# A change to a kernel

A Trainium2 kernel in raw Bass. Each change is traced through the code before it is run; then its result is given, and at the end why.

## The kernel

This version passes the check below.

~~~python
from contextlib import ExitStack
import concourse.bass as bass
from concourse import mybir
F32 = mybir.dt.float32
F32R = mybir.dt.float32r
ALU = mybir.AluOpType
ACT = mybir.ActivationFunctionType
P = 128
EPS = 1e-5
DMA = 16
PACK = {}
_at = 0
for _name, _n in (("g1", 1), ("b1", 1), ("g2", 1), ("b2", 1), ("conv_w", 8), ("conv_b", 2),
                  ("dt_b", 2), ("D", 2), ("ffn_b1", 4), ("A_log", 32)):
    PACK[_name] = (_at, _at + _n)
    _at += _n
PACKED = _at
def build(nc, x, packed, win, xproj, dtproj, wout, w1, w2, ffn_b2, wg, wu, wd, out):
    B, L, DM = x.shape
    NE, _, FF = wg.shape
    NS = 16
    TOK = 512
    NCH = B * L // TOK
    NJ = TOK // P
    NB = TOK // L
    DI = win.shape[1] // 2
    NT = DI // P
    TAPS = 4
    FT = FF // P
    UNITS = NE * FT
    FFT = w1.shape[1] // P
    SLOTS = UNITS
    SWITCH = 20
    DA_RING, W_RING, GU_RING, SG_RING, HM_RING = 8, 2, 2, 2, 8
    BURST = 4
    POOL_ADDS = (1, 3, 5, 7, 9, 11, 13)
    BURST_AT = (4, 12, 20, 28)
    assert SLOTS == 2 * NS and DM == P and DA_RING == 2 * BURST
    BC = 2 * NS
    DTR = dtproj.shape[0]
    DT0 = 2 * BC
    XP = DT0 + DTR
    x_view = x.rearrange("(c b) (h p) d -> c p (b h) d", b=NB, p=P)
    out_view = out.rearrange("(c b) (h p) d -> c p (b h) d", b=NB, p=P)
    with ExitStack() as ctx:
        def sb(name, shape, dt=F32):
            return ctx.enter_context(nc.sbuf_tensor(name, shape, dt))
        def ps(name, shape):
            return ctx.enter_context(nc.psum_tensor(name, shape, F32))
        def sem(name):
            return ctx.enter_context(nc.semaphore(name))
        par = sb("par", [P, PACKED])
        a_neg = sb("a_neg", [P, NT, NS])
        win_sb = sb("win_sb", [P, 2 * DI])
        xproj_sb = sb("xproj_sb", [P, NT, XP])
        dtproj_sb = sb("dtproj_sb", [XP, DI])
        wout_sb = sb("wout_sb", [P, NT, DM])
        w1_sb = sb("w1_sb", [P, FFT * P])
        w2_sb = sb("w2_sb", [P, FFT, DM])
        b2_rows = sb("b2_rows", [P, DM])
        wg_hi = sb("wg_hi", [P, NE, FF], F32R)
        wg_lo = sb("wg_lo", [P, NE, FF], F32R)
        wu_hi = sb("wu_hi", [P, NE, FF], F32R)
        wu_lo = sb("wu_lo", [P, NE, FF], F32R)
        wd_sb = sb("wd_sb", [P, NE, FT, DM])
        ident = sb("ident", [P, P])
        ident_r = sb("ident_r", [P, P], F32R)
        pick = sb("pick", [2 * BC, BC])
        pick_r = sb("pick_r", [2 * BC, BC], F32R)
        minus_half = sb("minus_half", [P, NJ])
        one = sb("one", [P, 1])
        xf = sb("xf", [P, NJ, DM])
        xn1_hT = sb("xn1_hT", [P, TOK])
        xn1 = xn1_hT[:, :].rearrange("p (j d) -> p j d", d=DM)
        hT = xn1_hT
        xnT = sb("xnT", [P, TOK])
        xi = sb("xi", [P, NT, NB, L + TAPS - 1])
        xc = sb("xc", [P, NT, TOK])
        bcdt = sb("bcdt", [XP, TOK])
        sp_relu = sb("sp_relu", [P, NT, TOK])
        sz = sb("sz", [P, NT, TOK])
        bc = sb("bc", [2 * BC, TOK], F32R)
        bc_late = sb("bc_late", [2 * BC, TOK], F32R)
        dt = sb("dt", [P, NT, TOK])
        u = sb("u", [P, NT, TOK])
        b_rep = sb("b_rep", [P, 2, TOK])
        dA = sb("dA", [P, DA_RING, NT, NB, L])
        w = sb("w", [P, W_RING, NT, TOK])
        h = sb("h", [P, NT, TOK])
        y = sb("y", [P, NT, TOK])
        xb = sb("xb", [P, NJ, DM])
        x1 = sb("x1", [P, NJ, DM])
        xn2 = sb("xn2", [P, NJ, DM])
        fh = sb("fh", [P, FFT, TOK])
        sp_exp = fh[:, 0:NT, :]
        sp_log = fh[:, NT:2 * NT, :]
        y2 = fh[:, 0:NT, :]
        x_hi = sb("x_hi", [P, TOK], F32R)
        x_lo = sb("x_lo", [P, TOK], F32R)
        sg = sb("sg", [P, SG_RING, TOK])
        hm = sb("hm", [P, HM_RING, TOK])
        yT = xn2[:, :, :].rearrange("p j d -> p (j d)")
        w_stage = hm[:, :, :].rearrange("p (r e) f -> p r e f", e=2)
        res = sb("res", [P, NJ, DM])
        stats = sb("stats", [P, 4, NJ, 6])
        mv = sb("mv", [P, 4, NJ, 2])
        ve = sb("ve", [P, 4, NJ])
        rstd = sb("rstd", [P, 4, NJ])
        ps_g = ps("ps_g", [P, GU_RING, TOK])
        ps_u = ps("ps_u", [P, GU_RING, TOK])
        ps_y = ps("ps_y", [P, TOK])
        ps_b = ps("ps_b", [P, TOK])
        ps_c = ps("ps_c", [P, TOK])
        ps_m = ps("ps_m", [P, TOK])
        def col(name, k=0):
            return par[:, PACK[name][0] + k:PACK[name][0] + k + 1]
        par_loaded, small_loaded, wd_loaded = sem("par_loaded"), sem("small_loaded"), sem("wd_loaded")
        stage_loaded = [sem(f"stage_loaded{r}") for r in range(HM_RING // 2)]
        stage_hi, stage_lo = sem("stage_hi"), sem("stage_lo")
        ident_steps, consts_made, halves_made, a_exp, a_made = sem("ident_steps"), sem("consts_made"), sem("halves_made"), sem("a_exp"), sem("a_made")
        ring_zeroed, pads_zeroed = sem("ring_zeroed"), sem("pads_zeroed")
        xf_loaded, xb_loaded, stored = sem("xf_loaded"), sem("xb_loaded"), sem("stored")
        ln_steps = [sem(f"ln_steps{k}") for k in range(4)]
        ln_var = [sem(f"ln_var{k}") for k in range(4)]
        ln_rstd = [sem(f"ln_rstd{k}") for k in range(4)]
        ln_done = [sem(f"ln_done{k}") for k in range(4)]
        aggr_held = sem("aggr_held")
        m_full, m_free = sem("m_full"), sem("m_free")
        xi_ready = sem("xi_ready")
        conv_taps = sem("conv_taps")
        xc_ready = sem("xc_ready")
        sp_abs = sem("sp_abs")
        sp_exps = sem("sp_exps")
        sp_logs = sem("sp_logs")
        sp_rest = sem("sp_rest")
        sp_round = sem("sp_round")
        dt_ready, u_ready = sem("dt_ready"), sem("u_ready")
        bc_hi, bc_lo, bc_kept = sem("bc_hi"), sem("bc_lo"), sem("bc_kept")
        b_spread, c_spread, b_copied = sem("b_spread"), sem("c_spread"), sem("b_copied")
        dA_ready, w_ready = sem("dA_ready"), sem("w_ready")
        scanned, read_out, y_added = sem("scanned"), sem("read_out"), sem("y_added")
        y_begun = sem("y_begun")
        y2_ready = sem("y2_ready")
        x1_ready = sem("x1_ready")
        x_hi_ready = sem("x_hi_ready")
        gu_full, silu_ready, hm_ready, down_done = (
            sem("gu_full"), sem("silu_ready"), sem("hm_ready"), sem("down_done"))
        yT_ready = sem("yT_ready")
        def wait(eng, s, value):
            if not (isinstance(value, int) and value <= 0):
                eng.wait_ge(s, value)
        def has(i, off):
            return not isinstance(i, int) or 0 <= i + off < NCH
        M_USES = [(0, "z0", 0), (1, "z1", 0), (2, "turn1", 1), (3, "out_proj", -1), (4, "xi0", 1),
                  (7, "xi1", 1), (8, "turn2", -1), (9, "ffn1_0", -1), (10, "ffn1_1", -1), (11, "ffn1_2", -1),
                  (12, "ffn1_3", -1), (15, "ffn2", -1), (16, "x_proj", 1), (17, "dt0", 1), (18, "dt1", 1),
                  (19, "turn3", -1), (24, "turn4", -2)]
        LOOP0, LOOP1 = 2, NCH - 2
        def m_count(i, name):
            if not isinstance(i, int):
                return m_count(LOOP0, name) + (i - LOOP0) * len(M_USES)
            before = sum(has(j, off) for j in range(-1, i) for _, _, off in M_USES)
            names = [n for _, n, off in M_USES if has(i, off)]
            return before + names.index(name) + 1
        def add_to_y(eng, tt, i, n):
            g = i * NS + n
            eng.wait_ge(read_out, g + 1)
            if n == 0:
                eng.wait_ge(y_begun, 2 * (i + 1))
            wait(eng, y_added, g)
            tt(y[:, :, :], y[:, :, :], w[:, n % W_RING, :, :], ALU.add).then_inc(y_added, 1)
        ITER = list(range(-1, NCH + 2))
        def pipeline(eng, body):
            for i in ITER:
                if i < LOOP0 or i >= LOOP1:
                    body(i)
                elif i == LOOP0:
                    with eng.Fori(LOOP0, LOOP1) as r:
                        body(r)
        N_STAGE = 2 * NE // 2
        STAGE_RING = HM_RING // 2
        def stage_piece(i, k):
            at = {(0, 3 * p + 1): p for p in range(N_STAGE)}
            return at.get((i, k)) if isinstance(i, int) else None
        def unit_at(k):
            return (-2, UNITS - SWITCH + k) if k < SWITCH else (-1, k - SWITCH)
        def down_slot(j):
            burst = min(b for b in BURST_AT + (BURST_AT[0] + SLOTS,) if b > j)
            return burst + 2 if burst - j <= 3 else burst if burst - j <= 5 else j + 6
        block = ctx.enter_context(nc.Block())
        @block.sync
        def _(sp):
            sp.dma_start(xf[:, :, :], x_view[0, :, :, :]).then_inc(xf_loaded, DMA)
            sp.dma_start(par[:, :], packed).then_inc(par_loaded, DMA)
            sp.dma_start(win_sb[:, :], win).then_inc(small_loaded, DMA)
            sp.dma_start(xproj_sb[:, :, :], xproj.rearrange("(k p) n -> p k n", p=P)).then_inc(small_loaded, DMA)
            sp.dma_start(dtproj_sb[DT0:XP, :], dtproj).then_inc(small_loaded, DMA)
            sp.dma_start(wout_sb[:, :, :], wout.rearrange("(k p) n -> p k n", p=P)).then_inc(small_loaded, DMA)
            sp.dma_start(w1_sb[:, :], w1).then_inc(small_loaded, DMA)
            sp.dma_start(w2_sb[:, :, :], w2.rearrange("(k p) n -> p k n", p=P)).then_inc(small_loaded, DMA)
            sp.dma_start(b2_rows[:, :], ffn_b2).then_inc(small_loaded, DMA)
            def load_piece(s):
                src = (wg, wu)[s // (NE // 2)]
                e = 2 * (s % (NE // 2))
                wait(sp, stage_lo, s - STAGE_RING + 1)
                sp.dma_start(w_stage[:, s % STAGE_RING, :, :], src[e:e + 2, :, :].rearrange("e p f -> p e f")).then_inc(stage_loaded[s % STAGE_RING], DMA)
            for s in range(STAGE_RING):
                load_piece(s)
            sp.wait_ge(ln_done[0], 1)
            sp.dma_start(xf[:, :, :], x_view[1, :, :, :]).then_inc(xf_loaded, DMA)
            sp.dma_start(wd_sb[:, :, :, :], wd.rearrange("e (k p) d -> p e k d", p=P)).then_inc(wd_loaded, DMA)
            def body(i):
                if has(i, -1):
                    wait(sp, x1_ready, 3 * (i - 1))
                    sp.dma_start(xb[:, :, :], x_view[bass.ds(i - 1, 1), :, :, :].rearrange("c p j d -> p (c j) d")).then_inc(xb_loaded, DMA)
                if has(i, -2):
                    sp.wait_ge(m_free, m_count(i, "turn4"))
                    sp.dma_start(out_view[bass.ds(i - 2, 1), :, :, :].rearrange("c p j d -> p (c j) d"), res[:, :, :]).then_inc(stored, DMA)
                if has(i, 3):
                    wait(sp, ln_done[0], i + 3)
                    sp.dma_start(xf[:, :, :], x_view[bass.ds(i + 3, 1), :, :, :].rearrange("c p j d -> p (c j) d")).then_inc(xf_loaded, DMA)
            for i in ITER:
                if i < LOOP0 or i >= LOOP1 - 1:
                    body(i)
                    if i == -1:
                        for s in range(STAGE_RING, N_STAGE):
                            load_piece(s)
                elif i == LOOP0:
                    with sp.Fori(LOOP0, LOOP1 - 1) as r:
                        body(r)
            sp.wait_ge(stored, DMA * NCH)
        @block.tensor
        def _(pe):
            mm = nc.tensor.matmul
            def m_begin(i, name):
                wait(pe, m_free, m_count(i, name) - 1)
            def turn(dst, src):
                for j in range(NJ):
                    last = nc.tensor.transpose(dst[:, j * P:(j + 1) * P], src[:, j * P:(j + 1) * P], ident[:, :])
                return last
            def spread_b(c, n):
                if n == 0:
                    wait(pe, bc_lo, c + 1)
                wait(pe, b_copied, c * NS + n)
                mm(ps_b[:, :], pick_r[:, n:n + 1].to_broadcast([2 * BC, P]), bc[:, :],
                   start=True, stop=True).then_inc(b_spread, 1)
            def spread_c(c, n):
                if n == 0:
                    wait(pe, bc_kept, c + 1)
                wait(pe, read_out, c * NS + n)
                mm(ps_c[:, :], pick_r[:, NS + n:NS + n + 1].to_broadcast([2 * BC, P]), bc_late[:, :],
                   start=True, stop=True).then_inc(c_spread, 1)
            def up(c, k):
                e, f = divmod(k, FT)
                r = k % GU_RING
                g = c * UNITS + k
                if k == 0:
                    wait(pe, m_free, m_count(c + 1, "turn3"))
                if isinstance(c, int) and c == 0 and f == 0 and e % 2 == 0:
                    pe.wait_ge(stage_lo, N_STAGE)
                wait(pe, hm_ready, g - GU_RING + 1)
                for bank, hi, lo in ((ps_g, wg_hi, wg_lo), (ps_u, wu_hi, wu_lo)):
                    cols = slice(f * P, (f + 1) * P)
                    mm(bank[:, r, :], hi[:, e, cols], x_hi[:, :], start=True, stop=False)
                    mm(bank[:, r, :], hi[:, e, cols], x_lo[:, :], start=False, stop=False)
                    last = mm(bank[:, r, :], lo[:, e, cols], x_hi[:, :], start=False, stop=True)
                last.then_inc(gu_full, 1)
            def down(c, k):
                e, f = divmod(k, FT)
                if k == 0:
                    wait(pe, yT_ready, c)
                    if isinstance(c, int) and c == 0:
                        pe.wait_ge(wd_loaded, DMA)
                    mm(ps_y[:, :], ident_r[:, :], x_hi[:, :], start=True, stop=False)
                    mm(ps_y[:, :], ident_r[:, :], x_lo[:, :], start=False, stop=False)
                wait(pe, hm_ready, c * UNITS + k + 1)
                mm(ps_y[:, :], wd_sb[:, e, f, :], hm[:, k % HM_RING, :], start=False,
                   stop=(k == UNITS - 1)).then_inc(down_done, 1)
            def misc(i, name):
                m_begin(i, name)
                if name in ("z0", "z1"):
                    t = int(name[1])
                    mm(ps_m[:, :], win_sb[:, DI + t * P:DI + (t + 1) * P], xnT[:, :],
                       start=True, stop=True).then_inc(m_full, 1)
                elif name in ("xi0", "xi1"):
                    if name == "xi0":
                        wait(pe, m_free, m_count(i, "turn1"))
                    t = int(name[2])
                    mm(ps_m[:, :], win_sb[:, t * P:(t + 1) * P], xnT[:, :],
                       start=True, stop=True).then_inc(m_full, 1)
                elif name == "turn1":
                    wait(pe, ln_done[0], i + 2)
                    turn(ps_m, xn1[:, :, :].rearrange("p j d -> p (j d)")).then_inc(m_full, 1)
                elif name == "x_proj":
                    wait(pe, xc_ready, 2 * (i + 2))
                    for t in range(NT):
                        last = mm(ps_m[0:XP, :], xproj_sb[:, t, :], xc[:, t, :], start=(t == 0), stop=(t == NT - 1))
                    last.then_inc(m_full, 1)
                elif name in ("dt0", "dt1"):
                    t = int(name[2])
                    wait(pe, m_free, m_count(i, "x_proj"))
                    mm(ps_m[:, :], dtproj_sb[DT0:XP, t * P:(t + 1) * P], bcdt[DT0:XP, :],
                       start=True, stop=True).then_inc(m_full, 1)
                elif name == "out_proj":
                    wait(pe, y2_ready, i)
                    for j in range(NJ):
                        for t in range(NT):
                            last = mm(ps_m[:, j * P:(j + 1) * P], y2[:, t, j * P:(j + 1) * P], wout_sb[:, t, :],
                                      start=(t == 0), stop=(t == NT - 1))
                    last.then_inc(m_full, 1)
                elif name in ("turn2", "turn3"):
                    k = int(name[4]) - 1
                    wait(pe, ln_done[k], i)
                    turn(ps_m, xn2[:, :, :].rearrange("p j d -> p (j d)")).then_inc(m_full, 1)
                elif name.startswith("ffn1_"):
                    t = int(name[5])
                    wait(pe, m_free, m_count(i, "turn2"))
                    mm(ps_m[:, :], w1_sb[:, t * P:(t + 1) * P], hT[:, :], start=True, stop=True).then_inc(m_full, 1)
                elif name == "ffn2":
                    wait(pe, m_free, m_count(i, "ffn1_3"))
                    for j in range(NJ):
                        for t in range(FFT):
                            last = mm(ps_m[:, j * P:(j + 1) * P], fh[:, t, j * P:(j + 1) * P], w2_sb[:, t, :],
                                      start=(t == 0), stop=(t == FFT - 1))
                    last.then_inc(m_full, 1)
                elif name == "turn4":
                    wait(pe, yT_ready, i - 1)
                    turn(ps_m, yT).then_inc(m_full, 1)
            def body(i):
                for k in range(SLOTS):
                    for j in range(k - SLOTS, k):
                        if j + SLOTS > 0 and (down_slot(j) if j >= 0 else down_slot(j + SLOTS) - SLOTS) == k:
                            off, unit = unit_at(j) if j >= 0 else (-2, j + SLOTS - SWITCH)
                            if has(i, off):
                                down(i + off, unit)
                    if k % 2 == 0:
                        c, n = (0, k // 2 + 1) if k < SLOTS - 2 else (1, 0)
                        if has(i, c):
                            spread_b(i + c, n)
                    elif has(i, 0):
                        spread_c(i, k // 2)
                    off, unit = unit_at(k)
                    if has(i, off):
                        up(i + off, unit)
                    for slot, name, off in M_USES:
                        if slot == k and has(i, off):
                            misc(i, name)
            pe.wait_ge(consts_made, 3)
            pe.wait_ge(small_loaded, 7 * DMA)
            pipeline(pe, body)
        @block.scalar
        def _(act):
            fn = nc.scalar.activation
            def m_wait(i, name):
                act.wait_ge(m_full, m_count(i, name))
            def exps(c, n):
                g = c * NS + n
                wait(act, scanned, g - DA_RING + 1)
                for t in range(NT):
                    last = fn(dA[:, n % DA_RING, t, :, 1:L],
                              dt[:, t, :].rearrange("p (b l) -> p b l", b=NB)[:, :, 1:L],
                              ACT.Exp, scale=a_neg[:, t, n:n + 1])
                last.then_inc(dA_ready, 1)
            def burst(i, q):
                c, n0 = (i, (q + 1) * BURST) if q < 3 else (i + 1, 0)
                if q == 3:
                    wait(act, dt_ready, i + 2)
                for n in range(n0, n0 + BURST):
                    exps(c, n)
            def softplus_exp(i):
                act.wait_ge(sp_abs, 2 * (i + 2))
                fn(sp_exp, sp_exp, ACT.Exp, scale=-1.0).then_inc(sp_exps, 1)
            def softplus_log(i):
                act.wait_ge(sp_exps, i + 2)
                fn(sp_log, sp_exp, ACT.Ln, bias=1.0).then_inc(sp_logs, 1)
            def silu(c, k):
                g = c * UNITS + k
                act.wait_ge(gu_full, g + 1)
                wait(act, hm_ready, g - SG_RING + 1)
                fn(sg[:, k % SG_RING, :], ps_g[:, k % GU_RING, :], ACT.Silu).then_inc(silu_ready, 1)
            def copy_b(c, n):
                g = c * NS + n
                act.wait_ge(b_spread, g + 1)
                wait(act, w_ready, g - 1)
                fn(b_rep[:, n % 2, :], ps_b[:, :], ACT.Copy).then_inc(b_copied, 1)
            def begin_y(i):
                wait(act, y2_ready, i)
                for t in range(NT):
                    fn(y[:, t, :], xc[:, t, :], ACT.Copy, scale=col("D", t)).then_inc(y_begun, 1)
            def misc(i, name):
                m_wait(i, name)
                if name in ("z0", "z1"):
                    t = int(name[1])
                    wait(act, y2_ready, i)
                    fn(sz[:, t, :], ps_m[:, :], ACT.Silu).then_inc(m_free, 1)
                elif name == "turn1":
                    fn(xnT[:, :], ps_m[:, :], ACT.Identity, scale=col("g1"), bias=col("b1")).then_inc(m_free, 1)
                elif name in ("xi0", "xi1"):
                    t = int(name[2])
                    wait(act, sp_rest, 2 * (i + 1))
                    wait(act, u_ready, i + 1)
                    v = ps_m[:, :].rearrange("p (b l) -> p b l", b=NB)
                    fn(xi[:, t, :, TAPS - 1:], v, ACT.Copy).then_inc(xi_ready, 1)
                    fn(xc[:, t, :].rearrange("p (b l) -> p b l", b=NB), v, ACT.Copy,
                       scale=col("conv_w", TAPS * t + TAPS - 1)).then_inc(m_free, 1)
                elif name == "x_proj":
                    wait(act, bc_lo, i + 1)
                    fn(bcdt[:, :], ps_m[0:XP, :], ACT.Copy).then_inc(m_free, 1)
                elif name in ("dt0", "dt1"):
                    t = int(name[2])
                    if t == 0:
                        wait(act, dt_ready, i + 1)
                        if has(i, -1):
                            wait(act, m_full, m_count(i, "ffn2"))
                    fn(sp_exp[:, t, :], ps_m[:, :], ACT.Abs, bias=col("dt_b", t)).then_inc(sp_abs, 1)
                    fn(sp_relu[:, t, :], ps_m[:, :], ACT.Relu, bias=col("dt_b", t)).then_inc(m_free, 1)
                elif name == "turn2":
                    fn(hT[:, :], ps_m[:, :], ACT.Identity, scale=col("g2"), bias=col("b2")).then_inc(m_free, 1)
                elif name.startswith("ffn1_"):
                    t = int(name[5])
                    if t == 0 and has(i, 0):
                        wait(act, dt_ready, i + 1)
                    fn(fh[:, t, :], ps_m[:, :], ACT.Relu, bias=col("ffn_b1", t)).then_inc(m_free, 1)
                elif name == "turn3":
                    wait(act, gu_full, UNITS * (i - 1))
                    fn(x_hi[:, :], ps_m[:, :], ACT.Copy).then_inc(x_hi_ready, 1)
            def split_hi(s):
                dst = (wg_hi, wu_hi)[s // (NE // 2)]
                e = 2 * (s % (NE // 2))
                act.wait_ge(stage_loaded[s % STAGE_RING], DMA * (s // STAGE_RING + 1))
                fn(dst[:, e:e + 2, :], w_stage[:, s % STAGE_RING, :, :], ACT.Copy).then_inc(stage_hi, 1)
            def conv_silu(i, t):
                act.wait_ge(conv_taps, (TAPS - 1) * (2 * (i + 1) + t + 1))
                fn(xc[:, t, :], xc[:, t, :], ACT.Silu, bias=col("conv_b", t)).then_inc(xc_ready, 1)
            def body(i):
                for k in range(SLOTS):
                    if k % 2 == 0:
                        c, n = (0, k // 2 + 1) if k < SLOTS - 2 else (1, 0)
                        if has(i, c):
                            copy_b(i + c, n)
                    if k == 1 and has(i, 0):
                        begin_y(i)
                    if k in BURST_AT:
                        q = BURST_AT.index(k)
                        if has(i, 0 if q < 3 else 1):
                            burst(i, q)
                        if q == 2 and has(i, 1):
                            softplus_exp(i)
                    if k == 23 and has(i, -2):
                        act.wait_ge(down_done, UNITS * (i - 1))
                        fn(yT, ps_y[:, :], ACT.Copy).then_inc(yT_ready, 1)
                    off, unit = unit_at(k)
                    if has(i, off):
                        silu(i + off, unit)
                    for slot, name, off in M_USES:
                        if slot == k and has(i, off) and name not in ("out_proj", "ffn2", "turn4"):
                            misc(i, name)
                    if k in (9, 11) and has(i, 1):
                        conv_silu(i, 0 if k == 9 else 1)
                    if k == 24 and has(i, 1):
                        softplus_log(i)
                    if stage_piece(i, k) is not None:
                        split_hi(stage_piece(i, k))
            act.wait_ge(par_loaded, DMA)
            lo, hi = PACK["A_log"]
            fn(a_neg[:, :, :].rearrange("p t n -> p (t n)"), par[:, lo:hi], ACT.Exp).then_inc(a_exp, 1)
            act.wait_ge(a_made, 1)
            act.wait_ge(ring_zeroed, 1)
            act.wait_ge(pads_zeroed, 1)
            pipeline(act, body)
        @block.vector
        def _(dve):
            tt, ts, stt = nc.vector.tensor_tensor, nc.vector.tensor_scalar, nc.vector.scalar_tensor_tensor
            def ln_stats(k, c, src):
                for j in range(NJ):
                    last = nc.vector.bn_stats(stats[:, k, j, :], src[:, j * P:(j + 1) * P])
                last.then_inc(ln_steps[k], 1)
                dve.wait_ge(ln_steps[k], 2 * c + 1)
                dve.sem_inc(aggr_held, 1)
                for j in range(NJ):
                    last = nc.vector.bn_aggr(mv[:, k, j, :], stats[:, k, j, :])
                last.then_inc(ln_steps[k], 1)
                dve.wait_ge(ln_steps[k], 2 * c + 2)
                ts(ve[:, k, :], mv[:, k, :, 1], EPS, None, ALU.add).then_inc(ln_var[k], 1)
            def ln_norm(k, c, dst, src):
                dve.wait_ge(ln_rstd[k], c + 1)
                for j in range(NJ):
                    last = ts(dst[:, j, :], src[:, j * P:(j + 1) * P], mv[:, k, j, 0:1], rstd[:, k, j:j + 1],
                              ALU.subtract, ALU.mult)
                return last
            def norm1(c):
                ln_norm(0, c, xn1, flat(xf)).then_inc(ln_done[0], 1)
            def flat(tile):
                return tile[:, :, :].rearrange("p j d -> p (j d)")
            def scan(i, n):
                g = i * NS + n
                dve.wait_ge(dA_ready, g + 1)
                dve.wait_ge(w_ready, g + 1)
                wait(dve, read_out, g)
                nc.vector.tensor_tensor_scan(
                    flat(h), dA[:, n % DA_RING, :, :, :].rearrange("p t b l -> p (t b l)"),
                    w[:, n % W_RING, :, :].rearrange("p t l -> p (t l)"), 0.0, ALU.mult, ALU.add).then_inc(scanned, 1)
            def read(i, n):
                g = i * NS + n
                dve.wait_ge(scanned, g + 1)
                dve.wait_ge(c_spread, g + 1)
                tt(w[:, n % W_RING, :, :], h[:, :, :], ps_c[:, :].unsqueeze(1).to_broadcast([P, NT, TOK]),
                   ALU.mult).then_inc(read_out, 1)
            def gate(i):
                dve.wait_ge(y_added, NS * i)
                dve.wait_ge(m_free, m_count(i - 1, "z1"))
                if has(i, 0):
                    dve.wait_ge(dt_ready, i + 1)
                tt(y2, y[:, :, :], sz[:, :, :], ALU.mult).then_inc(y2_ready, 1)
            def residual1(i):
                dve.wait_ge(xb_loaded, DMA * i)
                dve.wait_ge(m_full, m_count(i, "out_proj"))
                tt(flat(x1), flat(xb), ps_m[:, :], ALU.add).then_inc(m_free, 1)
                dve.wait_ge(m_free, m_count(i, "out_proj"))
                ln_stats(1, i - 1, flat(x1))
            def residual3(i):
                dve.wait_ge(x1_ready, 3 * i)
                dve.wait_ge(m_full, m_count(i, "ffn2"))
                tt(flat(x1), flat(x1), ps_m[:, :], ALU.add).then_inc(m_free, 1)
                dve.wait_ge(m_free, m_count(i, "ffn2"))
                ln_stats(2, i - 1, flat(x1))
            def conv(i, t):
                dve.wait_ge(m_free, m_count(i, f"xi{t}"))
                acc = xc[:, t, :].rearrange("p (b l) -> p b l", b=NB)
                for k in range(TAPS - 1):
                    if k:
                        dve.wait_ge(conv_taps, (TAPS - 1) * (2 * (i + 1) + t) + k)
                    stt(acc, xi[:, t, :, k:k + L], col("conv_w", TAPS * t + k), acc,
                        ALU.mult, ALU.add).then_inc(conv_taps, 1)
            def times(c, k):
                g = c * UNITS + k
                dve.wait_ge(silu_ready, g + 1)
                wait(dve, down_done, g - HM_RING + 1)
                tt(hm[:, k % HM_RING, :], sg[:, k % SG_RING, :], ps_u[:, k % GU_RING, :], ALU.mult).then_inc(hm_ready, 1)
            def split_bc(i):
                dve.wait_ge(m_free, m_count(i, "x_proj"))
                wait(dve, b_spread, NS * (i + 1))
                wait(dve, bc_kept, i + 1)
                nc.vector.tensor_copy(bc[:, :], bcdt[0:2 * BC, :]).then_inc(bc_hi, 1)
                dve.wait_ge(bc_hi, i + 2)
                tt(bc[BC:2 * BC, :], bcdt[BC:2 * BC, :], bc[BC:2 * BC, :].bitcast(F32), ALU.subtract).then_inc(bc_lo, 1)
            def recur(i, k):
                n = k // 2
                if k % 2 == 0:
                    scan(i, n)
                else:
                    read(i, n)
                    if n not in POOL_ADDS:
                        add_to_y(dve, tt, i, n)
            def body(i):
                for k in range(SLOTS):
                    if k == 0 and has(i, -1):
                        gate(i)
                    if k == 28 and has(i, 1):
                        split_bc(i)
                    if has(i, 0) and (k in BURST_AT or k - 1 in BURST_AT):
                        recur(i, k)
                    for j in {**{b: () for b in BURST_AT}, **{b + 1: (b, b + 1) for b in BURST_AT}}.get(k, (k,)):
                        off, unit = unit_at(j)
                        if has(i, off):
                            times(i + off, unit)
                    if k == 19 and has(i, -1):
                        dve.wait_ge(x_hi_ready, i)
                        tt(x_lo[:, :], ps_m[:, :], x_hi[:, :].bitcast(F32), ALU.subtract).then_inc(m_free, 1)
                    if has(i, 0) and not (k in BURST_AT or k - 1 in BURST_AT):
                        recur(i, k)
                    if k == 3 and has(i, -1):
                        residual1(i)
                    if k == 6 and has(i, -1):
                        ln_norm(1, i - 1, xn2, flat(x1)).then_inc(ln_done[1], 1)
                    if k == 7 and has(i, 1):
                        conv(i, 0)
                    if k == 9 and has(i, 1):
                        conv(i, 1)
                    if k == 15 and has(i, -1):
                        residual3(i)
                    if k == 17 and has(i, -1):
                        ln_norm(2, i - 1, xn2, flat(x1)).then_inc(ln_done[2], 1)
                    if k == 22 and has(i, 1):
                        dve.wait_ge(sp_exps, i + 2)
                        ts(xi[:, :, :, TAPS - 1:], sp_exp.rearrange("p t (b l) -> p t b l", b=NB), 1.0, -1.0,
                           ALU.add, ALU.add).then_inc(sp_round, 1)
                    if k == 24 and has(i, -2):
                        dve.wait_ge(m_full, m_count(i, "turn4"))
                        ln_stats(3, i - 2, ps_m[:, :])
                    if k == 26 and has(i, -2):
                        wait(dve, stored, DMA * (i - 2))
                        ln_norm(3, i - 2, res, ps_m[:, :]).then_inc(m_free, 1)
                    if k == 26 and has(i, 2):
                        dve.wait_ge(xf_loaded, DMA * (i + 3))
                        ln_stats(0, i + 2, flat(xf))
                    if k == 30 and has(i, 2):
                        dve.wait_ge(m_full, m_count(i, "turn1"))
                        if has(i, -1):
                            dve.wait_ge(m_full, m_count(i, "ffn1_3"))
                        norm1(i + 2)
            dve.wait_ge(xf_loaded, DMA)
            ln_stats(0, 0, flat(xf))
            norm1(0)
            nc.vector.memset(dA[:, :, :, :, 0:1], 0.0).then_inc(ring_zeroed, 1)
            nc.vector.memset(xi[:, :, :, 0:TAPS - 1], 0.0).then_inc(pads_zeroed, 1)
            dve.wait_ge(a_exp, 1)
            ts(a_neg[:, :, :], a_neg[:, :, :], -1.0, None, ALU.mult).then_inc(a_made, 1)
            pipeline(dve, body)
        @block.gpsimd
        def _(pool):
            tt = nc.gpsimd.tensor_tensor
            def rsqrt(k, c):
                pool.wait_ge(ln_var[k], c + 1)
                tt(rstd[:, k, :], ve[:, k, :], minus_half[:, :], ALU.pow).then_inc(ln_rstd[k], 1)
            def dbx(c, n):
                g = c * NS + n
                pool.wait_ge(b_copied, g + 1)
                wait(pool, y_added, g - W_RING + 1)
                if n == 0:
                    pool.wait_ge(u_ready, c + 1)
                tt(w[:, n % W_RING, :, :], u[:, :, :], b_rep[:, n % 2, :].unsqueeze(1).to_broadcast([P, NT, TOK]),
                   ALU.mult).then_inc(w_ready, 1)
            def softplus_sum(i, part):
                e = sp_exp.rearrange("p t (b l) -> p t b l", b=NB)
                if part == 0:
                    pool.wait_ge(sp_round, i + 2)
                    pool.wait_ge(sp_logs, i + 2)
                    tt(e, e, xi[:, :, :, TAPS - 1:], ALU.subtract).then_inc(sp_rest, 1)
                elif part == 1:
                    pool.wait_ge(sp_rest, 2 * (i + 1) + 1)
                    tt(sp_log, sp_log, sp_exp, ALU.add).then_inc(sp_rest, 1)
                else:
                    pool.wait_ge(sp_rest, 2 * (i + 2))
                    pool.wait_ge(m_free, m_count(i, "dt1"))
                    wait(pool, dA_ready, NS * (i + 1))
                    tt(dt[:, :, :], sp_relu[:, :, :], sp_log, ALU.add).then_inc(dt_ready, 1)
            def residual2(i):
                pool.wait_ge(ln_done[1], i)
                tt(x1[:, :, :], x1[:, :, :], xb[:, :, :], ALU.add).then_inc(x1_ready, 1)
                pool.wait_ge(x1_ready, 3 * (i - 1) + 1)
                tt(x1[:, :, :], x1[:, :, :], b2_rows[:, :].unsqueeze(1).to_broadcast([P, NJ, DM]), ALU.add).then_inc(x1_ready, 2)
            def scale_xc(i):
                pool.wait_ge(dt_ready, i + 2)
                wait(pool, w_ready, NS * (i + 1))
                tt(u[:, :, :], dt[:, :, :], xc[:, :, :], ALU.mult).then_inc(u_ready, 1)
            def keep_bc(i):
                pool.wait_ge(bc_lo, i + 2)
                wait(pool, c_spread, NS * (i + 1))
                tt(bc_late[:, :], bc[:, :].bitcast(F32), one[0:2 * BC, :].to_broadcast([2 * BC, TOK]), ALU.mult).then_inc(bc_kept, 1)
            def split_lo(s):
                hi, lo = ((wg_hi, wg_lo), (wu_hi, wu_lo))[s // (NE // 2)]
                e = 2 * (s % (NE // 2))
                pool.wait_ge(stage_hi, s + 1)
                tt(lo[:, e:e + 2, :], w_stage[:, s % STAGE_RING, :, :], hi[:, e:e + 2, :].bitcast(F32),
                   ALU.subtract).then_inc(stage_lo, 1)
            def body(i):
                for k in range(SLOTS):
                    for ln, slot, off in ((1, 4, -1), (2, 16, -1), (3, 25, -2), (0, 28, 2)):
                        if k == slot and has(i, off):
                            rsqrt(ln, i + off)
                    if k == 9 and has(i, -1):
                        residual2(i)
                    if k % 2 == 0 and has(i, 0) and k // 2 - 1 in POOL_ADDS:
                        add_to_y(pool, tt, i, k // 2 - 1)
                    if k % 2 == 0 and k < SLOTS - 2 and has(i, 0):
                        dbx(i, k // 2 + 1)
                    if k == SLOTS - 2 and has(i, 1):
                        dbx(i + 1, 0)
                    if k in (24, 25, 26) and has(i, 1):
                        softplus_sum(i, k - 24)
                    if k == SLOTS - 3 and has(i, 1):
                        scale_xc(i)
                    if k == SLOTS - 1 and has(i, 1):
                        keep_bc(i)
                    if stage_piece(i, k) is not None:
                        split_lo(stage_piece(i, k))
            nc.gpsimd.memset(minus_half[:, :], -0.5).then_inc(halves_made, 1)
            nc.gpsimd.memset(one[:, :], 1.0).then_inc(halves_made, 1)
            nc.gpsimd.memset(ident[:, :], 0.0).then_inc(ident_steps, 1)
            nc.gpsimd.memset(pick[:, :], 0.0).then_inc(ident_steps, 1)
            pool.wait_ge(ident_steps, 2)
            nc.gpsimd.affine_select(out=ident[:, :], in_=ident[:, :], compare_op=ALU.not_equal, fill=1.0,
                                    base=0, pattern=[[-1, P]], channel_multiplier=1).then_inc(consts_made, 1)
            for part in range(2):
                nc.gpsimd.affine_select(out=pick[:, :], in_=pick[:, :], compare_op=ALU.not_equal, fill=1.0,
                                        base=-part * BC, pattern=[[-1, BC]], channel_multiplier=1).then_inc(ident_steps, 1)
                pool.wait_ge(ident_steps, 3 + part)
            pool.wait_ge(consts_made, 1)
            pool.wait_ge(halves_made, 2)
            rsqrt(0, 0)
            nc.gpsimd.tensor_copy(ident_r[:, :], ident[:, :]).then_inc(consts_made, 1)
            nc.gpsimd.tensor_copy(pick_r[:, :], pick[:, :]).then_inc(consts_made, 1)
            pipeline(pool, body)
def kernel(L0_attn_x, L0_attn_in_proj_w, L0_attn_conv_w, L0_attn_conv_b, L0_attn_x_proj_w, L0_attn_dt_proj_w,
           L0_attn_dt_proj_b, L0_attn_A_log, L0_attn_D, L0_attn_out_proj_w, L0_attn_ln1_g, L0_attn_ln1_b,
           L0_attn_ln2_g, L0_attn_ln2_b, L0_attn_ffn_w1, L0_attn_ffn_b1, L0_attn_ffn_w2, L0_attn_ffn_b2,
           L0_ffn_Wg, L0_ffn_Wu, L0_ffn_Wd):
    import numpy as np
    import concourse.bacc as bacc
    from concourse.bass_utils import run_bass_kernel_spmd
    def channels(a, tail=1):
        a = np.asarray(a).reshape(-1, P, tail)
        return a.transpose(1, 0, 2).reshape(P, -1)
    parts = {
        "g1": channels(L0_attn_ln1_g), "b1": channels(L0_attn_ln1_b),
        "g2": channels(L0_attn_ln2_g), "b2": channels(L0_attn_ln2_b),
        "conv_w": channels(L0_attn_conv_w, 4), "conv_b": channels(L0_attn_conv_b),
        "dt_b": channels(L0_attn_dt_proj_b), "D": channels(L0_attn_D),
        "ffn_b1": channels(L0_attn_ffn_b1), "A_log": channels(L0_attn_A_log, 16),
    }
    xp = np.asarray(L0_attn_x_proj_w)
    rank = np.asarray(L0_attn_dt_proj_w).shape[1]
    arrays = {
        "x": np.asarray(L0_attn_x),
        "packed": np.concatenate([parts[k] for k in PACK], axis=1),
        "win": np.asarray(L0_attn_in_proj_w).T,
        "xproj": np.concatenate([xp[rank:], xp[rank:], xp[:rank]], axis=0).T,
        "dtproj": np.asarray(L0_attn_dt_proj_w).T,
        "wout": np.asarray(L0_attn_out_proj_w).T,
        "w1": np.asarray(L0_attn_ffn_w1).T,
        "w2": np.asarray(L0_attn_ffn_w2).T,
        "ffn_b2": np.broadcast_to(np.asarray(L0_attn_ffn_b2), (P, P)),
        "wg": np.asarray(L0_ffn_Wg), "wu": np.asarray(L0_ffn_Wu), "wd": np.asarray(L0_ffn_Wd),
    }
    arrays = {k: np.ascontiguousarray(v) for k, v in arrays.items()}
    nc = bacc.Bacc("TRN2", target_bir_lowering=False, num_devices=1, dynamic_dma_scratch_size=1024)
    args = {k: nc.dram_tensor(k, v.shape, mybir.dt.from_np(v.dtype), kind="ExternalInput").ap()
            for k, v in arrays.items()}
    out = nc.dram_tensor("out", arrays["x"].shape, F32, kind="ExternalOutput").ap()
    build(nc, **args, out=out)
    r = run_bass_kernel_spmd(nc, [arrays], core_ids=[0])
    return r.results[0]["out"]
~~~

## The check

Each version is built for the chip and then run in the instruction-level simulator with its race detector on. The run must end, and the outputs must be finite and agree with the reference within bounds. A version can fail by a data race, a semaphore race, a deadlock, NaN or inf, wrong values, a read of memory that it has not written, or a refusal by the build. The simulator fills memory that was never written with NaN and refuses most reads of bytes that still belong to an earlier tile.

## Change 1, to the kernel above

~~~diff
--- before.py
+++ after.py
@@ -151,7 +151,7 @@
                 eng.wait_ge(s, value)
         def has(i, off):
             return not isinstance(i, int) or 0 <= i + off < NCH
-        M_USES = [(0, "z0", 0), (1, "z1", 0), (2, "turn1", 1), (3, "out_proj", -1), (4, "xi0", 1),
+        M_USES = [(1, "z0", 0), (2, "z1", 0), (3, "turn1", 1), (4, "out_proj", -1), (5, "xi0", 1),
                   (7, "xi1", 1), (8, "turn2", -1), (9, "ffn1_0", -1), (10, "ffn1_1", -1), (11, "ffn1_2", -1),
                   (12, "ffn1_3", -1), (15, "ffn2", -1), (16, "x_proj", 1), (17, "dt0", 1), (18, "dt1", 1),
                   (19, "turn3", -1), (24, "turn4", -2)]
@@ -184,6 +184,12 @@
             return at.get((i, k)) if isinstance(i, int) else None
         def unit_at(k):
             return (-2, UNITS - SWITCH + k) if k < SWITCH else (-1, k - SWITCH)
+        def in_burst(k):
+            return any(b <= k < b + 4 for b in BURST_AT)
+        def c_state(k):
+            if in_burst(k):
+                return k // 2 if k in BURST_AT or k - 2 in BURST_AT else None
+            return k // 2 if k % 2 == 1 else None
         def down_slot(j):
             burst = min(b for b in BURST_AT + (BURST_AT[0] + SLOTS,) if b > j)
             return burst + 2 if burst - j <= 3 else burst if burst - j <= 5 else j + 6
@@ -333,12 +339,12 @@
                             off, unit = unit_at(j) if j >= 0 else (-2, j + SLOTS - SWITCH)
                             if has(i, off):
                                 down(i + off, unit)
-                    if k % 2 == 0:
-                        c, n = (0, k // 2 + 1) if k < SLOTS - 2 else (1, 0)
+                    if k % 2 == 1:
+                        c, n = divmod(k // 2 + 2, NS)
                         if has(i, c):
                             spread_b(i + c, n)
-                    elif has(i, 0):
-                        spread_c(i, k // 2)
+                    if has(i, 0) and c_state(k) is not None:
+                        spread_c(i, c_state(k))
                     off, unit = unit_at(k)
                     if has(i, off):
                         up(i + off, unit)
@@ -434,8 +440,8 @@
                 fn(xc[:, t, :], xc[:, t, :], ACT.Silu, bias=col("conv_b", t)).then_inc(xc_ready, 1)
             def body(i):
                 for k in range(SLOTS):
-                    if k % 2 == 0:
-                        c, n = (0, k // 2 + 1) if k < SLOTS - 2 else (1, 0)
+                    if k % 2 == 1:
+                        c, n = divmod(k // 2 + 2, NS)
                         if has(i, c):
                             copy_b(i + c, n)
                     if k == 1 and has(i, 0):
@@ -556,21 +562,19 @@
                 for k in range(SLOTS):
                     if k == 0 and has(i, -1):
                         gate(i)
-                    if k == 28 and has(i, 1):
-                        split_bc(i)
-                    if has(i, 0) and (k in BURST_AT or k - 1 in BURST_AT):
-                        recur(i, k)
-                    for j in {**{b: () for b in BURST_AT}, **{b + 1: (b, b + 1) for b in BURST_AT}}.get(k, (k,)):
-                        off, unit = unit_at(j)
-                        if has(i, off):
-                            times(i + off, unit)
+                    if k in BURST_AT and has(i, 0):
+                        for j in range(k, k + 4):
+                            recur(i, j)
+                    if k == 4 and has(i, -1):
+                        residual1(i)
+                    off, unit = unit_at(k)
+                    if has(i, off):
+                        times(i + off, unit)
                     if k == 19 and has(i, -1):
                         dve.wait_ge(x_hi_ready, i)
                         tt(x_lo[:, :], ps_m[:, :], x_hi[:, :].bitcast(F32), ALU.subtract).then_inc(m_free, 1)
-                    if has(i, 0) and not (k in BURST_AT or k - 1 in BURST_AT):
+                    if has(i, 0) and not in_burst(k):
                         recur(i, k)
-                    if k == 3 and has(i, -1):
-                        residual1(i)
                     if k == 6 and has(i, -1):
                         ln_norm(1, i - 1, xn2, flat(x1)).then_inc(ln_done[1], 1)
                     if k == 7 and has(i, 1):
@@ -594,6 +598,8 @@
                     if k == 26 and has(i, 2):
                         dve.wait_ge(xf_loaded, DMA * (i + 3))
                         ln_stats(0, i + 2, flat(xf))
+                    if k == 27 and has(i, 1):
+                        split_bc(i)
                     if k == 30 and has(i, 2):
                         dve.wait_ge(m_full, m_count(i, "turn1"))
                         if has(i, -1):
@@ -656,7 +662,7 @@
                    ALU.subtract).then_inc(stage_lo, 1)
             def body(i):
                 for k in range(SLOTS):
-                    for ln, slot, off in ((1, 4, -1), (2, 16, -1), (3, 25, -2), (0, 28, 2)):
+                    for ln, slot, off in ((1, 5, -1), (2, 16, -1), (3, 25, -2), (0, 28, 2)):
                         if k == slot and has(i, off):
                             rsqrt(ln, i + off)
                     if k == 9 and has(i, -1):
~~~

### Trace

1. Hunks in order.
- `M_USES`: z0, z1, turn1, out_proj and xi0 each move one slot later (1, 2, 3, 4, 5). They use `ps_m`, `m_full` and `m_free`.
- New helpers `in_burst` and `c_state`: pure index functions.
- Tensor body: `spread_b` moves to odd slots with `divmod(k // 2 + 2, NS)`, and `spread_c` follows `c_state` (`ps_b`, `ps_c`, `b_spread`, `c_spread`).
- Scalar body: `copy_b` gets the same odd-slot indices (`b_rep`, `b_copied`).
- Vector body: at 4, 12, 20 and 28 it runs `recur` for four slots at once. `residual1` moves from slot 3 to slot 4, behind that block; each `times` goes to its own slot.
- `split_bc` moves from the start of slot 28 to late slot 27.
- Pool: the rsqrt of layer norm 1 moves from slot 4 to slot 5.

2. Do the B indices cover each state once? k=1 gives (0,2), k=3 gives (0,3), k=27 gives (0,15), k=29 gives (1,0) and k=31 gives (1,1). Iteration -1 therefore issues (0,0) and (0,1), and iteration 0 continues with 2. PE and ACT use the same formula, so `b_spread` and `b_copied` run through consecutive g. `copy_b` for g waits on `w_ready` g-1, which means dbx g-2 has finished with `b_rep[n % 2]`. `spread_b` waits on `b_copied` g before reusing `ps_b`. Both buffers stay guarded.

3. Do the C indices cover each state? Odd k outside the bursts gives 1→0, 3→1, 9→4, 11→5, 17→8, 19→9, 25→12, 27→13. Inside them, 4→2, 6→3, 12→6, 14→7, 20→10, 22→11, 28→14, 30→15. That is 0 to 15 in order, and `wait(pe, read_out, c * NS + n)` protects the single bank `ps_c`.

4. Is `bc` overwritten too early in the moved `split_bc`? At i=0, slot 27, it waits for `b_spread` 16. PE issues `spread_b(0,15)` at its slot 27, needing `b_copied` 15, the copy of state 14 at ACT slot 25. That copy needs `w_ready` 13, dbx 12 at Pool slot 22. It in turn needs `y_added` 11, and add 10 is in the Vector burst at 20. All of this precedes Vector slot 27. `spread_b(1,0)` then waits for `bc_lo` 2. `keep_bc` waits for `c_spread` 16, from PE slot 30, and for `bc_lo` 2. No hole is visible there.

5. Can the bursts be fed from the scan side? In the burst at 4, scan 2 needs dbx 2 (Pool slot 2) and scan 3 needs dbx 3 (Pool slot 4). Pool slot 4 first runs add 1, whose read 1 is at Vector slot 3. dbx 3 also needs `b_copied` 4, from ACT slot 3. With rsqrt 1 at Pool slot 5, Pool does not block on a layer norm that comes after the burst. dA 2 and 3 come from the ACT burst at the previous slot 28. For the burst at 28, scan 15 needs dbx 15 (Pool slot 28), behind add 13, whose read is at Vector slot 27. Add 15 is Vector's own. The ACT exps at 12 need `scanned` up to 4 for state 11, and scans 0 to 3 are issued by Vector slot 4. These close.

6. What must PE get through to feed a burst? The second read in the burst at b executes
`dve.wait_ge(c_spread, g + 1)`,
and its `spread_c` is issued only at PE slot b+2. So nothing that PE waits for in slots b, b+1, or in b+2 before the spread, may come from Vector code after the burst. `up` at slots b and b+1 waits for the `times` of slots b-2 and b-1, which are earlier. `down_slot` puts j = b-3..b-1 at b+2, so those also read products made before b. `misc` waits too.

7. `misc` near 12, 20 and 28: ffn1_3 at 12 needs the `m_free` of ffn1_2, from ACT slot 11. There is no entry at 13, 14, 20, 21, 22 or 28 to 30. These three bursts are clean.

8. `misc` near 4: out_proj is at slot 4, xi0 at slot 5. For i=0, `has(0,-1)` is false, so out_proj is absent. xi0 then waits only for turn1, freed by ACT at slot 3. Iteration 0 gets through.

9. Now i=1, where chunks 0, 1 and 2 are all in flight. PE slot 4: `spread_c(1,2)` waits for `read_out` 18 (16+2), from Vector slot 3, then out_proj runs and raises `m_full`. PE slot 5: `spread_b(1,4)`, `c_state(5)` is None, then `misc(i, "xi0")`. That starts with
`wait(pe, m_free, m_count(i, name) - 1)`.
The use just before xi0 is out_proj, so the value includes the release of out_proj. Which instruction gives it? Only
`tt(flat(x1), flat(xb), ps_m[:, :], ALU.add).then_inc(m_free, 1)` in `residual1`.

10. Where is that on Vector? At k == 4 the order is `for j in range(k, k + 4): recur(i, j)` and then `residual1(i)`. The loop issues scan 2, read 2, add 2, scan 3, read 3. Read 3 has g = 19 and waits for `c_spread` 20. PE gives that count in `spread_c(1,3)` at slot 6, behind xi0's wait in slot 5.

11. Can anything break this ring? `m_free` is raised once per use, and use n+1 starts only after release n, so no spare increment can stand in for out_proj's. An engine's wait stalls its own later instructions, so PE cannot reach slot 6. The Trainium skill's tensor engine page allows only weight loads to be pulled ahead of matmuls in flight; that does not carry a matmul's semaphore wait past a blocked stream. Vector cannot reach `residual1`: its queue is strict FIFO. The ring is: read 3 → `c_spread` 20 → PE slot 6 → xi0 at PE slot 5 → `m_free` of out_proj → `residual1` → read 3. It needs no timing luck.

12. Does the case exist? It needs i-1, i and i+1 all to be chunks, hence NCH ≥ 3. The input shape is not printed, but `Fori(LOOP0, LOOP1)` from 2 to NCH-2 only makes sense for NCH above 4, so i=1 meets it.

13. Remaining places. turn1 overwrites `xnT` only after z1's release in the `m_free` chain. `gate` still waits for z1's release from the previous iteration. The conv at Vector slot 7 follows xi0 on ACT, which would be fine if xi0 ran. No race shows in iterations -1 and 0.

14. Weighing: the B, C and `split_bc` moves hold. The ring at i=1 between PE slots 5 and 6 and Vector slot 4 is certain on every schedule, and nothing earlier was found to fail. The forecast is that the run stops with PE waiting on `m_free` and Vector on `c_spread`.

Verdict before the run: it deadlocks (chance of passing: 3 in 100).

### Result

The version deadlocked.

~~~text
DeadlockException: Deadlock detected!
simulate(): machine quiescent with 7 timeline(s) still parked — deadlock:
  Core 0: ACT waits for PE, PE waits for ACT.
  The program has branches, so an instruction said to be still to come may never run.
  Core 0: ACT is stuck at I-2731 (EventSemaphore, just before kernel.py:409): m_full (Sem136) is 18 and must be >= 19. PE I-292 (Matmult, kernel.py:295) would add 1, but comes 1 instruction after I-291, where PE is stuck; 66 more instructions would add to it.
  Core 0: PE is stuck at I-291 (EventSemaphore, just before kernel.py:295): m_free (Sem137) is 17 and must be >= 18. ACT I-2733 (Activation, kernel.py:410) would add 1, but comes 2 instructions after I-2731, where ACT is stuck; 67 more instructions would add to it.
  Core 0: DVE is stuck at I-4216 (TensorTensor, kernel.py:513): c_spread (Sem152) is 19 and must be >= 20. PE I-294 (Matmult, kernel.py:257) would add 1, but comes 2 instructions after I-291, where PE is stuck; 60 more instructions would add to it.
  Core 0: SP is stuck at I-82 (DMACopy, kernel.py:227): ln_done0 (Sem131) is 3 and must be >= 4. DVE I-4430 (TensorScalarPtr, kernel.py:494) would add 1, but comes 134 instructions after I-4216, where DVE is stuck; 1 more instruction would add to it.
  Core 0: PL is stuck at I-6015 (TensorTensor, kernel.py:621): ln_var1 (Sem124) is 0 and must be >= 1. DVE I-4232 (TensorScalarPtr, kernel.py:490) would add 1, but comes 12 instructions after I-4216, where DVE is stuck; 4 more instructions would add to it.
~~~

## Trying a fix

Steps 9 to 11 found this fault at i=1: PE I-291 needs `m_free` 18 for xi0 as use 19, after out_proj; DVE I-4216, read 3, needs `c_spread` 20. ACT's `m_full` 19 is that same xi0. The moved `residual1` needs xi0 behind `spread_c(1,3)`, so at slot 6.

~~~diff
--- before.py
+++ after.py
@@ -152,5 +152,5 @@
         def has(i, off):
             return not isinstance(i, int) or 0 <= i + off < NCH
-        M_USES = [(1, "z0", 0), (2, "z1", 0), (3, "turn1", 1), (4, "out_proj", -1), (5, "xi0", 1),
+        M_USES = [(1, "z0", 0), (2, "z1", 0), (3, "turn1", 1), (4, "out_proj", -1), (6, "xi0", 1),
                   (7, "xi1", 1), (8, "turn2", -1), (9, "ffn1_0", -1), (10, "ffn1_1", -1), (11, "ffn1_2", -1),
                   (12, "ffn1_3", -1), (15, "ffn2", -1), (16, "x_proj", 1), (17, "dt0", 1), (18, "dt1", 1),
~~~

PE slot 6 issues `spread_c` for state 3 before `misc`, so read 3 ends the burst and `residual1` gives the release that xi0 awaits. The order of `M_USES` and every `m_count` stay the same. ACT frees xi0 in slot 6, before xi1 and `conv` in slot 7. The bursts at 12, 20 and 28 have no such use between their spreads. The remaining risk is a race in later iterations that the deadlock hid; a pass is likely. Chance of passing: 88 in 100.

The patched version passed the check.

The run confirms that the ring of iteration 1 is gone and that no race was hidden behind it in the simulated run; the patched version was not run on a chip. The patch cures the fault, since PE now passes the slot-6 `spread_c` before it waits. It gives up slot 5 for xi0, but keeps the bursts and every other move. Running `residual1` ahead of the burst in slot 4 is another place for a repair, which no run tested.

## Why change 1 failed

An in-order stream that waits for a bank's release must already have issued all that the releasing engine needs first. The rule comes from the code's waits and in-order streams. Before the change, `residual1` stood in Vector slot 3, ahead of the reads of slots 5 and 7. A chip would hang too (not run): the Trainium skill's page on debugging hangs lists unsatisfiable semaphore waits as a cause.

The trace in hindsight. Steps 9 to 11 decided it, and they hold. Step 12 rested on a guess, since the input shape is not printed; the message settles that iteration 1 has an out_proj and an xi0. Step 14's forecast of where PE and Vector stop is confirmed. The trace named no second fault, and the patched version passed. It keeps the B and C index moves, the `split_bc` move and the rsqrt slot, which agrees with steps 2 to 5.

To carry over. When several steps of one engine are grouped into a burst and another task is moved behind it, list everything the other engine must get through before it feeds the burst's last step. Check that none of its waits, including the release of a shared bank such as `ps_m`, comes from the moved task.
